# A change to a kernel

A Trainium2 kernel in raw Bass. Each change is traced through the code before it is run; then its result is given, and at the end why.

## The inputs

From the reference program:

~~~python
kernel_name = 'mk_xattn_ffn_d4_seqx_r8_31d0da'
~~~

The reference program's inputs, by name, type and shape:

~~~text
x: float32 [128, 64, 128]
ctx_768: float32 [128, 64, 96]
L0_xattn_Wq: float32 [128, 1024]
L0_xattn_Wk: float32 [96, 1024]
L0_xattn_Wv: float32 [96, 1024]
L0_xattn_Wo: float32 [1024, 128]
L0_xattn_bo: float32 [128]
L0_ffn_shared_w1: float32 [256, 128]
L0_ffn_shared_w2: float32 [128, 256]
L0_ffn_expert_w1: float32 [8, 256, 128]
L0_ffn_expert_w2: float32 [8, 128, 256]
L0_ffn_router_w: float32 [8, 128]
L0_ffn_ln_gamma: float32 [128]
L0_ffn_ln_beta: float32 [128]
L1_xattn_Wq: float32 [128, 128]
L1_xattn_bq: float32 [128]
L1_xattn_Wk: float32 [96, 128]
L1_xattn_bk: float32 [128]
L1_xattn_Wv: float32 [96, 128]
L1_xattn_bv: float32 [128]
L1_xattn_Wo: float32 [128, 128]
L1_xattn_bo: float32 [128]
L1_ffn_w1: float32 [128, 512]
L1_ffn_b1: float32 [512]
L1_ffn_w2: float32 [512, 128]
L1_ffn_b2: float32 [128]
L2_xattn_Wq: float32 [128, 1024]
L2_xattn_Wk: float32 [96, 1024]
L2_xattn_Wv: float32 [96, 1024]
L2_xattn_Wo: float32 [1024, 128]
L2_xattn_bo: float32 [128]
L2_ffn_m1: float32 [128, 64]
L2_ffn_m2: float32 [64, 8, 64]
L2_ffn_mb: float32 [8, 64]
L2_ffn_w1: float32 [128, 8, 64]
L2_ffn_w2: float32 [64, 8, 128]
L2_ffn_b2: float32 [128]
L3_xattn_w_q: float32 [128, 1024]
L3_xattn_w_k: float32 [96, 1024]
L3_xattn_w_v: float32 [96, 1024]
L3_xattn_w_out: float32 [1024, 128]
L3_xattn_b_out: float32 [128]
L3_ffn_gate_w: float32 [8, 128]
L3_ffn_experts_gate_up: float32 [8, 352, 128]
L3_ffn_experts_down: float32 [8, 128, 176]
L3_ffn_shared_gate_w: float32 [352, 128]
L3_ffn_shared_up_w: float32 [352, 128]
L3_ffn_shared_down_w: float32 [128, 352]
L3_ffn_shared_expert_gate_w: float32 [1, 128]
~~~

## The kernel

This version passes the check below. Parts that the changes do not touch are left out, as marked.

~~~python
from contextlib import ExitStack
import numpy as np
import concourse.bass as bass
from concourse import mybir
F32 = mybir.dt.float32
F32R = mybir.dt.float32r
ALU = mybir.AluOpType
ACT = mybir.ActivationFunctionType
AX = mybir.AxisListType
P = 128
D = 128
CTX = 96
SEQ = 64
NT = 64
G = 4
NG = NT // G
GT = G * P
EPS = 1e-5
class Core:
    def __init__(self, nc, ctx, dram):
        self.nc, self.dram = nc, dram
        def sb(name, shape, dt=F32):
            return ctx.enter_context(nc.sbuf_tensor(name, shape, dt))
# ... lines 24 to 27 left out
        self.xT = [sb(f"xT{s}", [P, GT]) for s in range(2)]
# ... lines 29 to 33 left out
        self.ident = sb("ident", [P, P])
# ... lines 35 to 37 left out
        self.psum = ctx.enter_context(nc.psum_tensor("bank", [P, 8, 512], F32))
        self.bank = [self.psum[:, i, :] for i in range(8)]
# ... lines 40 to 45 left out
    def sb(name, shape, dt=F32):
        return stack.enter_context(nc.sbuf_tensor(name, shape, dt))
    def sem(name):
        taken.append(nc.alloc_semaphore(name))
        return taken[-1]
# ... lines 51 to 54 left out
        last = nc.vector.tensor_scalar(c.xh[:, t, :], c.x[:, j * G + t, :], c.stats[:, j * G + t, 0:1],
                                       c.rstd[:, bass.ds(j * G + t, 1)], ALU.subtract, ALU.mult)
# ... lines 57 to 60 left out
        last = nc.tensor.transpose(bank[:, t * P:(t + 1) * P], c.xh[:, t, :], c.ident[:, :])
    last.then_inc(xt_done, 1)
def keep_transposed(nc, act, c, bank, j, slot, xt_done, xT_ready, affine=None):
    act.wait_ge(xt_done, j + 1)
    if affine is None:
        nc.scalar.activation(c.xT[slot][:, :], bank[:, :], ACT.Copy).then_inc(xT_ready, 1)
# ... lines 67 to 69 left out
def split_transposed(nc, dve, c, j, slot, xT_ready, xT_split):
    dve.wait_ge(xT_ready, j + 1)
    nc.vector.tensor_copy(c.xT_hi[slot][:, :], c.xT[slot][:, :]).then_inc(xT_split, 1)
# ... lines 73 to 90 left out
        last = nc.vector.bn_stats(c.bn[:, t, :], c.x[:, i * G + t, :])
# ... lines 92 to 95 left out
        last = nc.vector.bn_aggr(c.group_stats[:, t, :], c.bn[:, t, :])
# ... lines 97 to 99 left out
def load_stream(c):
    nc = c.nc
    with ExitStack() as st:
        _, sem = phase(nc, st)
# ... lines 104 to 106 left out
        with nc.Block() as block:
            @block.sync
            def _(sp):
# ... lines 110 to 112 left out
                sp.dma_start(c.ident[:, :], c.dram["ident"]).then_inc(ident_in, 16)
# ... lines 114 to 127 left out
class TokenScales:
    def __init__(self, c, tag, sb, sem, twice=False):
        self.c, self.twice = c, twice
        self.first = sb(f"first_rstd{tag}", [P, NT])
# ... lines 132 to 136 left out
    def compute(self, dve):
        c, vector = self.c, self.c.nc.vector
        r = c.rstd[:, 0:NT]
        count = [0]
        def link(ins):
            count[0] += 1
            ins.then_inc(self.chain, 1)
            dve.wait_ge(self.chain, count[0])
# ... lines 145 to 161 left out
class Softmax:
# ... lines 163 to 170 left out
        self.s_bank, self.pt_bank, self.o_bank = s_bank, c.bank[4], c.bank[7]
# ... lines 172 to 175 left out
    def start(self, pe):
        pe.sem_inc(self.S_done, 2)
        pe.sem_inc(self.O_done, 2)
        for free_at_first in (self.dA_kept, self.dB_kept, self.out_read):
            pe.sem_inc(free_at_first, 1)
# ... lines 181 to 202 left out
    def output(self, pe, i, k):
        self.wait_for_output(pe, i, k)
        for t in range(G):
            for h in range(2):
                last = self.c.nc.tensor.matmul(self.o_bank[:, t * D:(t + 1) * D], self.diag[:, k % 2, t, h, :],
                                               self.values[:, k % 2, t, h, :], start=(k == 0 and t == 0 and h == 0),
                                               stop=(k == self.KS - 1 and t == G - 1 and h == 1),
                                               skip_group_check=True)
        last.then_inc(self.O_done, 1)
    def keep_diag_first(self, act, i, k):
# ... lines 213 to 215 left out
        self.c.nc.scalar.activation(self.diag[0:SEQ, k % 2, :, :, 0:SEQ],
                                    self.pt_bank[0:SEQ, :].rearrange("p (t h q) -> p t h q", t=G, h=2),
                                    ACT.Copy).then_inc(self.dA_kept, 1)
# ... lines 219 to 233 left out
    def maxima(self, dve, i, k):
        dve.wait_ge(self.S_done, i * self.KS + k + 3)
        self.c.nc.vector.tensor_reduce(self.neg_max[:, k % 2, :],
                                       self.s_bank[k % len(self.s_bank)][:, :].rearrange("p (b q) -> p b q", b=8),
                                       axis=AX.X, op=ALU.max, negate=True).then_inc(self.max_ready, 1)
# ... lines 239 to 251 left out
        for slot in range(2):
# ... lines 253 to 255 left out
def split_context(nc, pool, c, ct, ct_hi, ct_lo, j, slot, turn, ct_in, ct_split):
    pool.wait_ge(ct_in[slot], 16 * (turn + 1))
# ... lines 258 to 262 left out
class Rotation:
# ... lines 264 to 266 left out
    def bank(self, step, fill):
        return self.banks[(2 * step + self.FILLS.index(fill)) % 4]
def wide_attention(c, tag, heads, dh, scale):
# ... lines 270 to 273 left out
    with ExitStack() as st:
        sb, sem0 = phase(nc, st)
        sem = lambda name: sem0(f"{name}_{tag}")
# ... lines 277 to 294 left out
        s_bank, o_bank = c.psum[:, 0:2, :], c.psum[:, 2:4, :]
        xt_bank = c.bank[0]
        w_in, bo_in, ct_in, ct_split = sem("w_in"), sem("bo_in"), [sem("ct_in0"), sem("ct_in1")], sem("ct_split")
# ... lines 298 to 318 left out
        with nc.Block() as block:
            @block.sync
            def _(sp):
                for dst, name in ((wv[:, :, :], "wv"), (wo[:, :, :], "wo"),
                                  (wq[:, :] if paired else wq[:, :, :], "wq"), (wk[:, :] if paired else wk[:, :, :], "wk")):
                    sp.dma_start(dst, dram[tag + name]).then_inc(w_in, 16)
# ... lines 325 to 327 left out
            def _(pool):
                for j in range(2):
                    split_context(nc, pool, c, ct, ct_hi, ct_lo, j, j, 0, ct_in, ct_split)
                def multiply(n, slot):
                    pool.wait_ge(inv_ready, n + 1)
                    nc.gpsimd.tensor_tensor(segments(prob[:, slot, :]), segments(prob[:, slot, :]),
                                            per_segment(inv[:, slot, :]), ALU.mult).then_inc(prob_ready, 1)
# ... lines 335 to 347 left out
            def _(pe):
                for always_free, n in ((Veven_kept, 2), (Vodd_kept, 2), (P_kept, 4), (T_kept, 4), (S_read, 1), (out_read, 1)):
                    pe.sem_inc(always_free, n)
                pe.wait_ge(w_in, 64)
# ... lines 352 to 397 left out
                def output(n, i, k, v_slot):
                    for s in range(4):
                        h = 2 * (s % 2) + s // 2 if paired else s
                        for u in range(2):
                            for b in range(2):
                                for t in range(2):
                                    last = nc.tensor.matmul(
                                        o_bank[b * SEQ:(b + 1) * SEQ, t, u * D:(u + 1) * D],
                                        probT[t * SEQ:(t + 1) * SEQ, 2 * s + u, b * SEQ:(b + 1) * SEQ],
                                        values[t * SEQ:(t + 1) * SEQ, v_slot, 2 * u + b, h, :],
                                        start=(k == 0 and s == 0 and u == 0), stop=(k == Q - 1 and s == 3 and u == 1),
                                        skip_group_check=True)
                    last.then_inc(O_done, 1)
# ... lines 411 to 477 left out
            def _(act):
                scales.roots(act)
                for r in range(rounds):
                    act.wait_ge(folded, r + 1)
                    hs = slice(r * 4, (r + 1) * 4)
                    if not paired:
                        nc.scalar.activation(A_hi[:, hs, :], c.bank[2 * r][:, 0:4 * K].rearrange("p (h k) -> p h k", h=4),
                                             ACT.Copy, scale=scale).then_inc(hi_kept, 1)
                    nc.scalar.activation(M_hi[:, hs, :], c.bank[2 * r + 1][0:K, :].rearrange("p (h d) -> p h d", h=4),
                                         ACT.Copy).then_inc(hi_kept, 1)
                if paired:
                    act.wait_ge(w_in, 64)
                    nc.scalar.activation(q_hi[:, :], wq[:, :], ACT.Copy).then_inc(hi_kept, 1)
                    nc.scalar.activation(k_hi[:, :], wk[:, :], ACT.Copy).then_inc(hi_kept, 1)
# ... lines 492 to 496 left out
                def keep_value(m, u, step):
                    act.wait_ge(V_done, 4 * m + u + 1)
                    nc.scalar.activation(values[:, step % 4, u, :, :].rearrange("p h d -> p (h d)"),
                                         rot.bank(step, f"V{u}")[:, :], ACT.Copy).then_inc(Veven_kept, 1)
                def keep_probs(n, half, step):
                    act.wait_ge(T_done, 2 * n + half + 1)
                    nc.scalar.activation(probT[:, 4 * half:4 * half + 4, :].rearrange("p s q -> p (s q)"),
                                         rot.bank(step, f"T{half}")[:, :], ACT.Copy).then_inc(T_kept, 1)
# ... lines 505 to 531 left out
            def _(dve):
# ... lines 533 to 535 left out
                for r in range(rounds):
                    hs = slice(r * 4, (r + 1) * 4)
                    if not paired:
                        dve.wait_ge(hi_kept, per * r + 1)
                        nc.vector.scalar_tensor_tensor(out=A_lo[:, hs, :].rearrange("p h k -> p (h k)"),
                                                       in0=c.bank[2 * r][:, 0:4 * K], scalar=scale,
                                                       in1=A_hi[:, hs, :].bitcast(F32).rearrange("p h k -> p (h k)"),
                                                       op0=ALU.mult, op1=ALU.subtract).then_inc(lo_kept, 1)
# ... lines 544 to 556 left out
                def maxima(n, prob_slot):
                    dve.wait_ge(S_done, n + 1)
                    nc.vector.tensor_reduce(neg_max[:, prob_slot, :], segments(s_bank.rearrange("p h c -> p (h c)")),
                                            axis=AX.X, op=ALU.max, negate=True).then_inc(max_ready, 1)
# ... lines 561 to 569 left out
                def keep_value(m, u, step):
                    dve.wait_ge(V_done, 4 * m + u + 1)
                    nc.vector.tensor_copy(values[:, step % 4, u, :, :].rearrange("p h d -> p (h d)"),
                                          rot.bank(step, f"V{u}")[:, :]).then_inc(Vodd_kept, 1)
# ... lines 574 to 611 left out
def narrow_attention(c, tag, heads, dh, scale):
# ... lines 613 to 616 left out
    with ExitStack() as st:
        sb, sem0 = phase(nc, st)
        sem = lambda name: sem0(f"{name}_{tag}")
# ... lines 620 to 632 left out
        m = Softmax(c, tag, heads, QF, [c.bank[b] for b in (1, 2, 3, 6)], sb, sem)
        xt_bank, qvy_bank = c.bank[0], c.bank[5]
        w_in, ct_in, ct_split, w_split = sem("w_in"), [sem("ct_in0"), sem("ct_in1")], sem("ct_split"), sem("w_split")
# ... lines 636 to 639 left out
        Y_done, sum_done = sem("Y_done"), sem("sum_done")
        x_done, bn_done, stats_done = (sem(n) for n in ("x_done", "bn_done", "stats_done"))
        loads = ((wq, "wq"), (wk, "wk"), (wv, "wv"), (wo, "wo"), (bq, "bq"), (bk, "bk"), (bv, "bv"), (bo, "bo"),
# ... lines 643 to 651 left out
        def before(i, k, lag):
            if k >= lag:
                return [(i, k - lag)]
            return [] if is_first(i) else [(i - 1, KS + k - lag)]
        scales = TokenScales(c, f"A{tag}", sb, sem)
        with nc.Block() as block:
            @block.sync
            def _(sp):
                for dst, name in loads:
                    sp.dma_start(dst[:, :], dram[tag + name]).then_inc(w_in, 16)
# ... lines 662 to 687 left out
            def _(pe):
                m.start(pe)
                pe.sem_inc(sum_done, 1)
                transpose_group(nc, pe, c, xt_bank, 0, xh_ready, xt_done)
                pe.wait_ge(w_in, 16 * len(loads))
# ... lines 693 to 709 left out
                def output(i, k):
                    pe.wait_ge(values_ready, 4 * (i * KS + k + 1))
                    m.wait_for_output(pe, i, k)
                    for t in range(G):
                        for h in range(2):
                            q0 = (k + h * KS) // QH * QF
                            last = nc.tensor.matmul(m.o_bank[q0:q0 + QF, t * P:(t + 1) * P], m.values[:, k % 2, t, h, :],
                                                    m.diag[:, k % 2, t, h, :], start=(k % QH == 0 and t == 0),
                                                    stop=(k % QH == QH - 1 and t == G - 1), skip_group_check=True)
                    last.then_inc(m.O_done, 1)
                def projection_out(i, more=True):
# ... lines 721 to 725 left out
                    last.then_inc(Y_done, 1)
# ... lines 727 to 731 left out
                def group(i, slot, turn):
                    first, more = is_first(i), turn is not None
# ... lines 734 to 761 left out
            def _(act):
                scales.roots(act)
                keep_transposed(nc, act, c, xt_bank, 0, 0, xt_done, xT_ready)
                act.wait_ge(w_in, 16 * len(loads))
                def keep_qk(j, slot):
# ... lines 767 to 769 left out
                    nc.scalar.activation(kT[slot][:, :], xt_bank[:, :], ACT.Identity, bias=bk[:, 0:1]).then_inc(k_kept, 1)
                def keep_out(i):
                    act.wait_ge(m.O_done, (i + 1) * KS + 2)
                    nc.scalar.activation(oT[:, :], m.o_bank[:, :], ACT.Copy).then_inc(m.out_read, 1)
                def group(i, slot, turn):
                    first, more = is_first(i), turn is not None
# ... lines 776 to 793 left out
            def _(dve):
                scales.compute(dve)
                normalise_group(nc, dve, c, 0, xh_ready, xt_done)
                dve.wait_ge(w_in, 16 * len(loads))
# ... lines 798 to 803 left out
                def keep_v(j, slot):
                    dve.wait_ge(V_done, j + 1)
                    nc.vector.tensor_tensor(v[slot][:, :, :], qvy_bank[:, :].rearrange("p (t f) -> p t f", t=G),
                                            bv[:, :].unsqueeze(1).to_broadcast([P, G, P]), ALU.add).then_inc(v_kept, 1)
# ... lines 808 to 814 left out
                def add_output(i):
                    dve.wait_ge(Y_done, i + 1)
# ... lines 817 to 826 left out
                def group(i, slot, turn):
                    first, more = is_first(i), turn is not None
# ... lines 829 to 858 left out
        self.engine, self.sem, self.base, self.per, self.n = engine, sem, i * per, per, 0
# ... lines 860 to 865 left out
class Experts:
    def __init__(self, c, tag, E, F, gated, paired, router_width, chain_length, norm_twice=False):
        self.norm_twice = norm_twice
        self.c, self.tag, self.E, self.F, self.gated, self.paired = c, tag, E, F, gated, paired
        self.R, self.chain_length = router_width, chain_length
# ... lines 871 to 875 left out
    def run(self, load_weights, prepare_dve, prepare_pool, prepare_pe, prepare_act, route, weights, affine, row_scale):
        c, tag, E, F, gated, R = self.c, self.tag, self.E, self.F, self.gated, self.R
        nc = c.nc
        C = self.C = self.first_chunk(E - 1) + 2
# ... lines 880 to 882 left out
        sb, sem = self.sb, self.sem
        h = sb(f"h{tag}", [F, NH, GT])
        silu = sb(f"silu{tag}", [F, NB, GT]) if gated else None
        logits = sb(f"logits{tag}", [P, G, R])
# ... lines 887 to 894 left out
        H_done, silu_done, h_ready, Y_done, Y_read, added, x_done = (
            sem(n) for n in ("H_done", "silu_done", "h_ready", "Y_done", "Y_read", "added", "x_done"))
# ... lines 897 to 902 left out
        scales = TokenScales(c, f"F{tag}", sb, sem, twice=self.norm_twice)
        with nc.Block() as block:
# ... lines 905 to 908 left out
            def _(pool):
                prepare_pool(pool)
                pool.sem_inc(Y_read, NY)
# ... lines 912 to 920 left out
            def _(pe):
                pe.sem_inc(h_ready, NB)
                if gated:
                    pe.sem_inc(silu_done, 2)
                transpose_group(nc, pe, c, xr_bank, 0, xh_ready, xt_done)
                prepare_pe(pe)
                def output(i, ex):
                    n = self.first_chunk(ex)
                    pe.wait_ge(h_ready, i * C + n + 2 + NB)
                    behind = 1 if E % 2 and ex == 0 else NY
                    pe.wait_ge(Y_read, i * E + ex - behind + 1 + NY)
                    for t in range(G):
                        for j in range(2):
                            last = nc.tensor.matmul(y_bank[ex % NY][:, t * D:(t + 1) * D],
                                                    h[:, (n + j) % NH, t * P:(t + 1) * P],
                                                    W2[:, 2 * ex + j, :], start=(t == 0 and j == 0),
                                                    stop=(t == G - 1 and j == 1), skip_group_check=True)
                    last.then_inc(Y_done, 1)
# ... lines 939 to 992 left out
            def _(dve):
# ... lines 994 to 997 left out
                def add(i, slot, ex):
                    dve.wait_ge(Y_done, i * E + ex + 1)
# ... lines 1000 to 1012 left out
                def group(i, slot, first):
# ... lines 1014 to 1023 left out
                    for n in range(C):
# ... lines 1025 to 1029 left out
                        if gated:
                            dve.wait_ge(silu_done, i * C + n + 3)
                            nc.vector.tensor_tensor(h[:, n % NH, :], up_bank[n % NB][0:F, :], silu[:, n % NB, :],
                                                    ALU.mult).then_inc(h_ready, 1)
# ... lines 1034 to 1067 left out
def ternary_moe(c):
    nc, dram = c.nc, c.dram
    E = 9
    x = Experts(c, "M0", E, P, False, False, 8, 10, norm_twice=True)
    with ExitStack() as st:
        x.sb, sem0 = phase(nc, st)
        x.sem = sem = lambda name: sem0(f"{name}_M0")
        sb = x.sb
        x.gates, x.top = sb("gatesM0", [P, 2, G, E]), sb("topM0", [P, G])
        order = sb("order8M0", [P, 8])
        probs, eq = sb("probsM0", [P, G, 8]), sb("eqM0", [P, G, 8])
        total, largest, key_max = sb("totalM0", [P, G]), sb("largestM0", [P, G]), sb("key_maxM0", [P, G])
# ... lines 1080 to 1084 left out
        w_in, wr_in = [sem("w1_in"), sem("w2_in")], sem("wr_in")
        batches = [range(n, min(n + 4, 2 * E)) for n in range(0, 2 * E, 4)]
        rounded, quant_ready, w_transposed, w_kept = sem("rounded"), sem("quant_ready"), sem("w_transposed"), sem("w_kept")
        def load_weights(sp):
            sp.dma_start(natural[0][:, :, :], dram["L0w1"]).then_inc(w_in[0], 16)
            sp.dma_start(natural[1][:, :, :], dram["L0w2"]).then_inc(w_in[1], 16)
            sp.dma_start(WR[:, :], dram["L0router"]).then_inc(wr_in, 16)
            sp.dma_start(affine[:, :], dram["L0affine"]).then_inc(wr_in, 16)
            sp.dma_start(order[:, :], dram["first8"]).then_inc(wr_in, 16)
        def prepare_dve(dve):
            count = [0]
            def link(ins):
                count[0] += 1
                ins.then_inc(rounded, 1)
                dve.wait_ge(rounded, count[0])
            for m, rows in ((0, 2 * E), (1, E)):
                dve.wait_ge(w_in[m], 16)
# ... lines 1102 to 1136 left out
        def prepare_act(act):
            for m, W in ((0, W1), (1, W2)):
                for b, chunks in enumerate(batches):
                    k = m * len(batches) + b
                    act.wait_ge(w_transposed, k + 1)
                    nc.scalar.activation(W[:, chunks.start:chunks.stop, :].rearrange("p n f -> p (n f)"),
                                         c.bank[k % 2][:, 0:len(chunks) * P], ACT.Copy).then_inc(w_kept, 1)
# ... lines 1144 to 1151 left out
def gated_moe(c):
    nc, dram = c.nc, c.dram
    E, F, C = 10, 120, 15
    x = Experts(c, "M3", E, F, True, True, 9, 20)
    with ExitStack() as st:
        x.sb, sem0 = phase(nc, st)
        x.sem = sem = lambda name: sem0(f"{name}_M3")
        sb = x.sb
        x.gates, x.top = sb("gatesM3", [P, 2, G, E]), sb("topM3", [P, G])
        order = sb("order8M3", [P, 8])
        probs, eq = sb("probsM3", [P, G, 8]), sb("eqM3", [P, G, 8])
        sigmoid = sb("sigmoid", [P, G])
        rest, eq2 = sb("restM3", [P, G, 8]), sb("eq2M3", [P, G, 8])
        total, largest, key_max = sb("totalM3", [P, G]), sb("largestM3", [P, G]), sb("key_maxM3", [P, G])
# ... lines 1166 to 1169 left out
        w_in, stored = sem("w_in"), sem("stored")
        def load_weights(sp):
            for dst, name in ((WR[:, :], "L3router"), (order[:, :], "first8"), (W1[:, :, :], "L3gate"),
                              (U1[:, :, :], "L3up"), (W2[:, :, :], "L3down")):
                sp.dma_start(dst, dram[name]).then_inc(w_in, 16)
# ... lines 1175 to 1179 left out
        def route(nc, ch, e, slot):
# ... lines 1181 to 1184 left out
            ] + softmax8(nc, ch, e, probs, total) + first_of_largest(
                nc, ch, probs, order, largest, eq, key_max) + [
                lambda: ch.link(nc.vector.scalar_tensor_tensor(out=rest[:, :, :], in0=eq[:, :, :], scalar=-2.0,
                                                               in1=probs[:, :, :], op0=ALU.mult, op1=ALU.add)),
            ] + first_of_largest(nc, ch, rest, order, largest, eq2, key_max) + [
                lambda: ch.link(nc.vector.tensor_tensor(eq[:, :, :], eq[:, :, :], eq2[:, :, :], ALU.add)),
                lambda: ch.link(nc.vector.tensor_tensor(x.gates[:, slot, :, 2:10], eq[:, :, :], probs[:, :, :],
                                                        ALU.mult)),
            ]
        def prepare_dve(dve):
            dve.wait_ge(w_in, 80)
# ... lines 1196 to 1205 left out
def piecewise_ffn(c):
    nc, dram = c.nc, c.dram
    N, LAG = 4, 3
    with ExitStack() as st:
        sb, sem0 = phase(nc, st)
        sem = lambda name: sem0(f"{name}_P1")
        w1, b1, w2, b2 = sb("pw1", [P, N * P]), sb("pb1", [P, N]), sb("pw2", [P, N, D]), sb("pb2", [P, D])
        shift = sb("pshift", [P, 3])
        hb, u, X, rest = (sb(n, [P, 2, GT]) for n in ("phb", "pu", "pX", "prest"))
        G0, G1, part, h = (sb(n, [P, N, GT]) for n in ("pG0", "pG1", "ppart", "ph"))
        y = sb("py", [P, G, D])
        h_bank, o_bank, xt_bank = c.bank[0:2], c.bank[4:6], c.bank[6]
        w_in, shift_set = sem("w_in"), sem("shift_set")
# ... lines 1219 to 1225 left out
        def before(i, n, lag):
            return (i, n - lag) if n >= lag else (i - 1, N + n - lag)
        scales = TokenScales(c, "P1", sb, sem)
        with nc.Block() as block:
            @block.sync
            def _(sp):
                for dst, name in ((w1[:, :], "L1w1"), (b1[:, :], "L1b1"), (w2[:, :, :], "L1w2"), (b2[:, :], "L1b2")):
                    sp.dma_start(dst, dram[name]).then_inc(w_in, 16)
            @block.gpsimd
            def _(pool):
# ... lines 1236 to 1238 left out
                with pool.Fori(0, NG) as i:
                    for n in range(N):
# ... lines 1241 to 1246 left out
                        nc.gpsimd.tensor_tensor(G1[:, n, :], G1[:, n, :], part[:, n, :], ALU.mult)\
                            .then_inc(product_ready, 1)
            @block.tensor
            def _(pe):
                for two_free in (hb_ready, u_ready, part_ready, out_read):
                    pe.sem_inc(two_free, 2)
                pe.sem_inc(sum_ready, N)
                pe.sem_inc(O_done, N)
                transpose_group(nc, pe, c, xt_bank, 0, xh_ready, xt_done)
                pe.wait_ge(w_in, 64)
                def hidden(i, n, slot):
                    if n == 0:
                        pe.wait_ge(xT_ready, i + 1)
                    pe.wait_ge(hb_ready, i * N + n + 1)
                    nc.tensor.matmul(h_bank[n % 2][:, :], w1[:, n * P:(n + 1) * P], c.xT[slot][:, :],
                                     start=True, stop=True).then_inc(H_done, 1)
                def output(i, n, slot):
                    pe.wait_ge(h_ready, i * N + n + 1)
                    if n == 0:
                        pe.wait_ge(out_read, i + 1)
                    for t in range(G):
                        last = nc.tensor.matmul(o_bank[slot][:, t * D:(t + 1) * D], h[:, n, t * P:(t + 1) * P],
                                                w2[:, n, :], start=(t == 0 and n == 0),
                                                stop=(t == G - 1 and n == N - 1), skip_group_check=True)
                    last.then_inc(O_done, 1)
                def group(i, slot, first):
                    for n in range(N):
                        if n < N - 2:
                            hidden(i, n + 2, slot)
                        else:
                            hidden(i + 1, n + 2 - N, 1 - slot)
                        if n == 1:
                            transpose_group(nc, pe, c, xt_bank, i + 1, xh_ready, xt_done)
                        if n >= LAG or not first:
                            output(*before(i, n, LAG), slot if n >= LAG else 1 - slot)
                hidden(0, 0, 0)
                hidden(0, 1, 0)
                sweep(pe, group)
                for n in range(N - LAG, N):
                    output(NG - 1, n, 1)
            @block.scalar
            def _(act):
                scales.roots(act)
                keep_transposed(nc, act, c, xt_bank, 0, 0, xt_done, xT_ready)
                act.wait_ge(shift_set, 3)
                act.wait_ge(w_in, 64)
# ... lines 1293 to 1297 left out
                def look_up(i, n):
# ... lines 1299 to 1301 left out
                    nc.scalar.activation(G0[:, n, :], X[:, n % 2, :], ACT.Gelu, bias=shift[:, 0:1])
                    nc.scalar.activation(G1[:, n, :], X[:, n % 2, :], ACT.Gelu, bias=shift[:, 1:2]).then_inc(knots, 1)
# ... lines 1304 to 1306 left out
                def group(i, slot, first):
                    for n in range(N):
# ... lines 1309 to 1312 left out
                        if n == 1:
                            keep_transposed(nc, act, c, xt_bank, i + 1, 1 - slot, xt_done, xT_ready)
                        if n or not first:
                            look_up(*before(i, n, 1))
# ... lines 1317 to 1320 left out
            def _(dve):
                scales.compute(dve)
                normalise_group(nc, dve, c, 0, xh_ready, xt_done)
                dve.wait_ge(w_in, 64)
# ... lines 1325 to 1327 left out
                def knot(i, n):
                    dve.wait_ge(u_ready, i * N + n + 3)
                    dve.wait_ge(part_ready, i * N + n + 1)
                    nc.vector.tensor_scalar(X[:, n % 2, :], u[:, n % 2, :], -GRID - 0.125 + 1.0 / 512, QUARTER,
                                            ALU.add, ALU.add).then_inc(X_ready, 1)
                def distance(i, n):
                    dve.wait_ge(X_ready, i * N + n + 1)
                    nc.vector.scalar_tensor_tensor(out=rest[:, n % 2, :], in0=X[:, n % 2, :], scalar=QUARTER,
# ... lines 1336 to 1345 left out
                def add_output(i, slot):
                    ch = Chain(dve, chain, i, 2)
                    dve.wait_ge(O_done, (i + 1) * N + N)
                    nc.vector.tensor_tensor(y[:, :, :], o_bank[slot][:, :].rearrange("p (t d) -> p t d", t=G),
                                            b2[:, :].unsqueeze(1).to_broadcast([P, G, D]), ALU.add).then_inc(out_read, 1)
# ... lines 1351 to 1355 left out
                def group(i, slot, first):
                    for n in range(N):
                        older = n >= LAG or not first
                        rounded_sum(i, n)
                        if older:
                            interpolated(*before(i, n, LAG))
                        knot(i, n)
                        if older:
                            rounded(*before(i, n, LAG))
# ... lines 1365 to 1367 left out
                        if n == N - 1 and not first:
                            add_output(i - 1, 1 - slot)
                            take_stats(nc, dve, c, i - 1, bn_done, stats_done)
                sweep(dve, group)
                for n in range(N - LAG, N):
                    interpolated(NG - 1, n)
                    rounded(NG - 1, n)
                add_output(NG - 1, 1)
                take_stats(nc, dve, c, NG - 1, bn_done, stats_done)
def masked_ffn(c):
    nc, dram = c.nc, c.dram
    DL, F, PARTS = 64, 512, 8
    with ExitStack() as st:
        sb, sem0 = phase(nc, st)
# ... lines 1382 to 1404 stand in the diff
        with nc.Block() as block:
            @block.sync
            def _(sp):
                for dst, name in loads:
                    sp.dma_start(dst, dram[name]).then_inc(w_in, 16)
            @block.gpsimd
# ... lines 1411 to 1456 stand in the diff
                        last = nc.tensor.matmul(o_bank[:, t * D:(t + 1) * D], chosenT[:, t % 2, f * P:(f + 1) * P],
                                                w2[:, f, :], start=(t == 0 and f == 0), stop=(t == G - 1 and f == 3),
                                                skip_group_check=True)
                    last.then_inc(Y_done, 1)
# ... lines 1461 to 1482 stand in the diff
                scales.roots(act)
                def keep_low_rank(i, slot):
# ... lines 1485 to 1504 stand in the diff
                normalise_group(nc, dve, c, 0, xh_ready, xt_done)
# ... lines 1506 to 1536 stand in the diff
                def finish(i):
                    dve.wait_ge(sum_done, i + 2)
                    xg = c.x[:, bass.ts(i, G), :]
                    nc.vector.tensor_tensor(xg, xg, b2[:, :].unsqueeze(1).to_broadcast([P, G, D]), ALU.add)\
                        .then_inc(x_done, 1)
                    dve.wait_ge(x_done, i + 1)
                    take_stats(nc, dve, c, i, bn_done, stats_done)
# ... lines 1544 to 1565 stand in the diff
    nc = c.nc
    with ExitStack() as st:
        _, sem = phase(nc, st)
        stored = sem("stored")
        with nc.Block() as block:
            @block.sync
            def _(sp):
                for q in range(4):
                    s = slice(q * NT // 4, (q + 1) * NT // 4)
                    sp.dma_start(c.dram["out"][:, s, :], c.x[:, s, :]).then_inc(stored, 16)
                sp.wait_ge(stored, 64)
ATTENTIONS = {
    "L0": dict(heads=8, dh=128, scale=128.0 ** -0.5),
    "L1": dict(heads=16, dh=8, scale=8.0 ** -0.5),
# ... lines 1580 to 1583 left out
def build(nc, dram, only=None):
# ... lines 1585 to 1592 left out
        if only not in (None, "fL3"):
            store_stream(c)
def lay_out(inp):
    a = {k: np.asarray(v) for k, v in inp.items()}
    o = {
# ... lines 1598 to 1600 left out
        "ident": np.eye(P, dtype=np.float32),
    }
    names = {"L0": "Wq Wk Wv Wo bo", "L1": "Wq Wk Wv Wo bo", "L2": "Wq Wk Wv Wo bo", "L3": "w_q w_k w_v w_out b_out"}
    for layer, cfg in ATTENTIONS.items():
        wq, wk, wv, wo, bo = (a[f"{layer}_xattn_{n}"] for n in names[layer].split())
        h, dh = cfg["heads"], cfg["dh"]
        o[f"{layer}bo"] = np.broadcast_to(bo, (P, D))
        if layer == "L1":
            o["L1wq"], o["L1wk"], o["L1wv"], o["L1wo"] = wq, wk, wv, wo
            o["L1bq"], o["L1bk"] = a["L1_xattn_bq"][:, None], a["L1_xattn_bk"][:, None]
            o["L1bv"] = np.broadcast_to(a["L1_xattn_bv"], (P, P))
            o["L1mask"] = np.repeat(np.eye(h, dtype=np.float32) * np.float32(cfg["scale"]), dh, axis=0)
# ... lines 1613 to 1617 left out
    w1 = np.concatenate([a["L0_ffn_shared_w1"][None], a["L0_ffn_expert_w1"]])
    w2 = np.concatenate([a["L0_ffn_shared_w2"][None], a["L0_ffn_expert_w2"]])
    o["L0w1"] = w1.reshape(18, P, D).transpose(1, 0, 2)
    o["L0w2"] = w2.transpose(1, 0, 2).reshape(D, 18, P)
    o["L0router"] = a["L0_ffn_router_w"].T
    o["L0affine"] = np.stack([a["L0_ffn_ln_gamma"], a["L0_ffn_ln_beta"]], 1)
    o["first8"] = np.broadcast_to(np.arange(8, 0, -1, dtype=np.float32), (P, 8))
    o["L1w1"] = a["L1_ffn_w1"]
    o["L1b1"] = a["L1_ffn_b1"].reshape(4, P).T
    o["L1w2"] = a["L1_ffn_w2"].reshape(4, P, D).transpose(1, 0, 2)
    o["L1b2"] = np.broadcast_to(a["L1_ffn_b2"], (P, D))
    o["L2m1"] = a["L2_ffn_m1"]
    o["L2m2"] = np.concatenate([a["L2_ffn_m2"].reshape(64, 512), a["L2_ffn_mb"].reshape(1, 512)])
# ... lines 1631 to 1637 stand in the diff
        return np.pad(rows, ((0, 0), (0, 8), (0, 0))).reshape(15, 120, D).transpose(2, 0, 1)
    o["L3gate"] = chunks(a["L3_ffn_shared_gate_w"], gu[:, 0])
    o["L3up"] = chunks(a["L3_ffn_shared_up_w"], gu[:, 1])
    down = np.concatenate([a["L3_ffn_shared_down_w"].T, a["L3_ffn_experts_down"].transpose(0, 2, 1).reshape(-1, D)])
    down = down.reshape(5, 2, 176, D)
    blocks = np.zeros((5, 2, 240, D), np.float32)
    blocks[:, 0, 0:176] = down[:, 0]
    blocks[:, 1, 56:232] = down[:, 1]
    o["L3down"] = blocks.reshape(20, 120, D).transpose(1, 0, 2)
    o["L3router"] = np.concatenate([a["L3_ffn_gate_w"], a["L3_ffn_shared_expert_gate_w"]]).T
    return {k: np.ascontiguousarray(v) for k, v in o.items()}
def kernel(**inputs):
    import concourse.bacc as bacc
# ... lines 1651 to 1658 left out
~~~

## The check

Each version is built for the chip and then run in the instruction-level simulator with its race detector on. The run must end, and the outputs must be finite and agree with the reference within bounds. A version can fail by a data race, a semaphore race, a deadlock, NaN or inf, wrong values, a read of memory that it has not written, or a refusal by the build. The simulator fills memory that was never written with NaN and refuses most reads of bytes that still belong to an earlier tile.

## Change 1, to the kernel above

~~~diff
--- before.py
+++ after.py
@@ -1382,23 +1382,26 @@
         sem = lambda name: sem0(f"{name}_K2")
         m1, m2, w1, w2, b2 = (sb("m1", [P, DL]), sb("m2", [DL + 1, F]), sb("kw1", [P, F]), sb("kw2", [P, G, D]),
                               sb("kb2", [P, D]))
-        order = sb("order64", [P, F // PARTS])
+        triangle, earlier = sb("triangle", [P, P]), sb("earlier", [P, P], F32R)
         lr = [sb(f"lr{s}", [DL + 1, GT]) for s in range(2)]
         eq = sb("eq", [P, 2, PARTS, F // PARTS])
-        largest, key_max = sb("klargest", [P, 2, PARTS]), sb("kkey_max", [P, 2, PARTS])
-        chosen, chosenT = sb("chosen", [P, 2, F]), sb("chosenT", [P, 2, F])
-        lr_bank, mask_bank, mid_bank, cT_bank, o_bank, xt_bank = (c.bank[0], c.bank[1:3], c.bank[3:5], c.bank[5],
-                                                                  c.bank[6], c.bank[7])
-        w_in, ones_set = sem("w_in"), sem("ones_set")
+        largest = sb("klargest", [P, 2, PARTS])
+        eqT = sb("eqT", [P, 2, F], F32R)
+        relu, first_mark, chosenT = sb("krelu", [P, 2, F]), sb("first_mark", [P, 2, F]), sb("chosenT", [P, 2, F])
+        mask_bank, mid_bank, eqT_bank, count_bank, o_bank, xt_bank = (c.bank[0:2], c.bank[2:4], c.bank[4], c.bank[5],
+                                                                      c.bank[6], c.bank[7])
+        lr_bank = xt_bank
+        w_in, ones_set, triangle_kept = sem("w_in"), sem("ones_set"), sem("triangle_kept")
         xh_ready, xt_done, xT_ready = sem("xh_ready"), sem("xt_done"), sem("xT_ready")
         lr_done, lr_ready = sem("lr_done"), sem("lr_ready")
-        mask_done, mid_done, largest_ready, eq_ready, key_ready, key_max_ready, picked, chosen_ready = (
-            sem(n) for n in ("mask_done", "mid_done", "largest_ready", "eq_ready", "key_ready", "key_max_ready", "picked",
-                             "chosen_ready"))
-        cT_done, cT_ready, Y_done = sem("cT_done"), sem("cT_ready"), sem("Y_done")
+        mask_done, mid_done, turned, count_done, Y_done = (
+            sem(n) for n in ("mask_done", "mid_done", "turned", "count_done", "Y_done"))
+        eqT_kept, relu_ready = sem("eqT_kept"), sem("relu_ready")
+        largest_ready, eq_ready, first_ready, chosen_ready = (
+            sem(n) for n in ("largest_ready", "eq_ready", "first_ready", "chosen_ready"))
         x_done, sum_done, bn_done, stats_done = sem("x_done"), sem("sum_done"), sem("bn_done"), sem("stats_done")
         loads = ((m1[:, :], "L2m1"), (m2[:, :], "L2m2"), (w1[:, :], "L2w1"), (w2[:, :, :], "L2w2"), (b2[:, :], "L2b2"),
-                 (order[:, :], "first64"))
+                 (triangle[:, :], "before64"))
         def before(i, t, lag):
             return (i, t - lag) if t >= lag else (i - 1, G + t - lag)
         scales = TokenScales(c, "K2", sb, sem)
@@ -1411,46 +1414,58 @@
             def _(pool):
                 for s in range(2):
                     nc.gpsimd.memset(lr[s][DL:DL + 1, :], 1.0).then_inc(ones_set, 1)
-                pool.wait_ge(w_in, 16 * len(loads))
+                def choose(i, t):
+                    n = i * G + t
+                    pool.wait_ge(first_ready, n + 2)
+                    pool.wait_ge(relu_ready, n + 1)
+                    pool.wait_ge(Y_done, n + 1)
+                    nc.gpsimd.tensor_tensor(chosenT[:, t % 2, :], first_mark[:, t % 2, :], relu[:, t % 2, :], ALU.mult)\
+                        .then_inc(chosen_ready, 1)
                 with pool.Fori(0, NG) as i:
                     for t in range(G):
-                        pool.wait_ge(eq_ready, i * G + t + 3)
-                        nc.gpsimd.tensor_tensor(eq[:, t % 2, :, :], eq[:, t % 2, :, :],
-                                                order[:, :].unsqueeze(1).to_broadcast([P, PARTS, F // PARTS]), ALU.mult)\
-                            .then_inc(key_ready, 1)
+                        choose(i, t)
             @block.tensor
             def _(pe):
-                for two_free in (eq_ready, chosen_ready, cT_done):
+                for two_free in (eq_ready, chosen_ready, Y_done):
                     pe.sem_inc(two_free, 2)
-                pe.sem_inc(cT_ready, 1)
+                pe.sem_inc(eqT_kept, 1)
+                pe.sem_inc(first_ready, 1)
+                pe.sem_inc(relu_ready, 2)
                 pe.sem_inc(sum_done, 1)
                 transpose_group(nc, pe, c, xt_bank, 0, xh_ready, xt_done)
                 pe.wait_ge(w_in, 16 * len(loads))
                 pe.wait_ge(ones_set, 2)
+                pe.wait_ge(triangle_kept, 1)
                 def low_rank(i, slot):
                     pe.wait_ge(xT_ready, i + 1)
                     nc.tensor.matmul(lr_bank[0:DL, :], m1[:, :], c.xT[slot][:, :], start=True, stop=True)\
                         .then_inc(lr_done, 1)
-                def products(i, t, slot):
-                    n = i * G + t
+                def logits(i, t, slot):
                     if t == 0:
                         pe.wait_ge(lr_ready, i + 1)
-                    pe.wait_ge(eq_ready, n + 1)
+                    pe.wait_ge(eq_ready, i * G + t + 1)
                     nc.tensor.matmul(mask_bank[t % 2][:, :], lr[slot][:, t * P:(t + 1) * P], m2[:, :],
                                      start=True, stop=True).then_inc(mask_done, 1)
-                    pe.wait_ge(chosen_ready, n + 1)
-                    nc.tensor.matmul(mid_bank[t % 2][:, :], c.xT[slot][:, t * P:(t + 1) * P], w1[:, :],
-                                     start=True, stop=True).then_inc(mid_done, 1)
                 def turn(i, t):
-                    n = i * G + t
-                    pe.wait_ge(chosen_ready, n + 3)
-                    pe.wait_ge(cT_ready, n + 1)
+                    pe.wait_ge(eq_ready, i * G + t + 3)
+                    pe.wait_ge(eqT_kept, i * G + t + 1)
+                    marks = eq[:, t % 2, :, :].rearrange("p j y -> p (j y)")
                     for f in range(4):
-                        last = nc.tensor.transpose(cT_bank[:, f * P:(f + 1) * P], chosen[:, t % 2, f * P:(f + 1) * P],
-                                                   c.ident[:, :])
-                    last.then_inc(cT_done, 1)
+                        last = nc.tensor.transpose(eqT_bank[:, f * P:(f + 1) * P], marks[:, f * P:(f + 1) * P], c.ident[:, :])
+                    last.then_inc(turned, 1)
+                def hidden(i, t, slot):
+                    pe.wait_ge(relu_ready, i * G + t + 1)
+                    for f in range(4):
+                        last = nc.tensor.matmul(mid_bank[t % 2][:, f * P:(f + 1) * P], w1[:, f * P:(f + 1) * P],
+                                                c.xT[slot][:, t * P:(t + 1) * P], start=True, stop=True)
+                    last.then_inc(mid_done, 1)
+                def count(i, t):
+                    pe.wait_ge(eqT_kept, i * G + t + 2)
+                    pe.wait_ge(first_ready, i * G + t + 1)
+                    nc.tensor.matmul(count_bank[:, :], earlier[:, :], eqT[:, t % 2, :], start=True, stop=True)\
+                        .then_inc(count_done, 1)
                 def output(i, t):
-                    pe.wait_ge(cT_ready, i * G + t + 2)
+                    pe.wait_ge(chosen_ready, i * G + t + 3)
                     if t == 0:
                         pe.wait_ge(sum_done, i + 1)
                     for f in range(4):
@@ -1461,22 +1476,28 @@
                 def group(i, slot, first):
                     for t in range(G):
                         if t < G - 1:
-                            products(i, t + 1, slot)
+                            logits(i, t + 1, slot)
                         else:
-                            products(i + 1, 0, 1 - slot)
-                        if t >= 2 or not first:
-                            output(*before(i, t, 2))
+                            logits(i + 1, 0, 1 - slot)
                         if t >= 1 or not first:
                             turn(*before(i, t, 1))
+                            hidden(*before(i, t, 1), slot if t >= 1 else 1 - slot)
+                        if t >= 3 or not first:
+                            output(*before(i, t, 3))
+                        if t >= 1 or not first:
+                            count(*before(i, t, 1))
                         if t == 0:
                             transpose_group(nc, pe, c, xt_bank, i + 1, xh_ready, xt_done)
                         if t == 1:
                             low_rank(i + 1, 1 - slot)
                 low_rank(0, 0)
-                products(0, 0, 0)
+                logits(0, 0, 0)
                 sweep(pe, group)
+                turn(NG - 1, G - 1)
+                hidden(NG - 1, G - 1, 1)
+                output(NG - 1, G - 3)
+                count(NG - 1, G - 1)
                 output(NG - 1, G - 2)
-                turn(NG - 1, G - 1)
                 output(NG - 1, G - 1)
             @block.scalar
             def _(act):
@@ -1485,20 +1506,28 @@
                     act.wait_ge(lr_done, i + 1)
                     nc.scalar.activation(lr[slot][0:DL, :], lr_bank[0:DL, :], ACT.Copy).then_inc(lr_ready, 1)
                 def keep_turned(i, t):
-                    act.wait_ge(cT_done, i * G + t + 3)
-                    nc.scalar.activation(chosenT[:, t % 2, :], cT_bank[:, :], ACT.Copy).then_inc(cT_ready, 1)
+                    act.wait_ge(turned, i * G + t + 1)
+                    nc.scalar.activation(eqT[:, t % 2, :], eqT_bank[:, :], ACT.Copy).then_inc(eqT_kept, 1)
+                def keep_relu(i, t):
+                    act.wait_ge(mid_done, i * G + t + 1)
+                    act.wait_ge(chosen_ready, i * G + t + 1)
+                    nc.scalar.activation(relu[:, t % 2, :], mid_bank[t % 2][:, :], ACT.Relu).then_inc(relu_ready, 1)
                 def group(i, slot, first):
                     for t in range(G):
                         if t >= 1 or not first:
                             keep_turned(*before(i, t, 1))
+                            keep_relu(*before(i, t, 1))
                         if t == 0:
                             keep_transposed(nc, act, c, xt_bank, i + 1, 1 - slot, xt_done, xT_ready)
                         if t == 1:
                             keep_low_rank(i + 1, 1 - slot)
+                act.wait_ge(w_in, 16 * len(loads))
+                nc.scalar.activation(earlier[:, :], triangle[:, :], ACT.Copy).then_inc(triangle_kept, 1)
                 keep_transposed(nc, act, c, xt_bank, 0, 0, xt_done, xT_ready)
                 keep_low_rank(0, 0)
                 sweep(act, group)
                 keep_turned(NG - 1, G - 1)
+                keep_relu(NG - 1, G - 1)
             @block.vector
             def _(dve):
                 scales.compute(dve)
@@ -1506,31 +1535,25 @@
                 dve.wait_ge(w_in, 16 * len(loads))
                 def per_part(a):
                     return a.unsqueeze(2).to_broadcast([P, PARTS, F // PARTS])
-                def logits(t):
+                def of_parts(t):
                     return mask_bank[t % 2][:, :].rearrange("p (j y) -> p j y", j=PARTS)
                 def find_largest(i, t):
                     dve.wait_ge(mask_done, i * G + t + 1)
-                    nc.vector.reduce_max(largest[:, t % 2, :], logits(t), AX.X).then_inc(largest_ready, 1)
+                    nc.vector.reduce_max(largest[:, t % 2, :], of_parts(t), AX.X).then_inc(largest_ready, 1)
                 def mark_largest(i, t):
                     dve.wait_ge(largest_ready, i * G + t + 1)
-                    nc.vector.tensor_tensor(eq[:, t % 2, :, :], logits(t), per_part(largest[:, t % 2, :]), ALU.is_equal)\
+                    if t >= 2 or not isinstance(i, int) or i >= 1:
+                        dve.wait_ge(turned, i * G + t - 1)
+                    nc.vector.tensor_tensor(eq[:, t % 2, :, :], of_parts(t), per_part(largest[:, t % 2, :]), ALU.is_equal)\
                         .then_inc(eq_ready, 1)
-                def find_key(i, t):
-                    dve.wait_ge(key_ready, i * G + t + 1)
-                    nc.vector.reduce_max(key_max[:, t % 2, :], eq[:, t % 2, :, :], AX.X).then_inc(key_max_ready, 1)
-                def mark_key(i, t):
-                    dve.wait_ge(key_max_ready, i * G + t + 1)
-                    nc.vector.tensor_tensor(eq[:, t % 2, :, :], eq[:, t % 2, :, :], per_part(key_max[:, t % 2, :]),
-                                            ALU.is_equal).then_inc(picked, 1)
-                def choose(i, t):
-                    dve.wait_ge(cT_done, i * G + t + 1)
-                    dve.wait_ge(mid_done, i * G + t + 1)
-                    dve.wait_ge(picked, i * G + t + 1)
-                    nc.vector.scalar_tensor_tensor(out=chosen[:, t % 2, :], in0=mid_bank[t % 2][:, :], scalar=0.0,
-                                                   in1=eq[:, t % 2, :, :].rearrange("p j y -> p (j y)"), op0=ALU.max,
-                                                   op1=ALU.mult).then_inc(chosen_ready, 1)
+                def keep_first(i, t):
+                    dve.wait_ge(count_done, i * G + t + 1)
+                    dve.wait_ge(chosen_ready, i * G + t + 1)
+                    nc.vector.scalar_tensor_tensor(out=first_mark[:, t % 2, :], in0=count_bank[:, :], scalar=0.0,
+                                                   in1=eqT[:, t % 2, :].bitcast(F32), op0=ALU.is_equal, op1=ALU.mult)\
+                        .then_inc(first_ready, 1)
                 def add_output(i):
-                    dve.wait_ge(Y_done, (i + 1) * G)
+                    dve.wait_ge(Y_done, (i + 1) * G + 2)
                     xg = c.x[:, bass.ts(i, G), :]
                     nc.vector.tensor_tensor(xg, o_bank[:, :].rearrange("p (t d) -> p t d", t=G), xg, ALU.add)\
                         .then_inc(sum_done, 1)
@@ -1544,22 +1567,17 @@
                 def group(i, slot, first):
                     for t in range(G):
                         find_largest(i, t)
-                        if t >= 1 or not first:
-                            find_key(*before(i, t, 1))
+                        if t >= 2 or not first:
+                            keep_first(*before(i, t, 2))
                         mark_largest(i, t)
-                        if t >= 1 or not first:
-                            mark_key(*before(i, t, 1))
-                            choose(*before(i, t, 1))
                         if t == 0:
                             normalise_group(nc, dve, c, i + 1, xh_ready, xt_done)
-                        if t == 2 and not first:
+                        if t == 3 and not first:
                             add_output(i - 1)
-                        if t == 3 and not first:
                             finish(i - 1)
                 sweep(dve, group)
-                find_key(NG - 1, G - 1)
-                mark_key(NG - 1, G - 1)
-                choose(NG - 1, G - 1)
+                keep_first(NG - 1, G - 2)
+                keep_first(NG - 1, G - 1)
                 add_output(NG - 1)
                 finish(NG - 1)
 def store_stream(c):
@@ -1631,7 +1649,7 @@
     o["L2w1"] = a["L2_ffn_w1"].reshape(D, 512)
     o["L2w2"] = a["L2_ffn_w2"].transpose(1, 0, 2).reshape(4, P, D).transpose(1, 0, 2)
     o["L2b2"] = np.broadcast_to(a["L2_ffn_b2"], (P, D))
-    o["first64"] = np.broadcast_to(np.arange(64, 0, -1, dtype=np.float32), (P, 64))
+    o["before64"] = np.kron(np.eye(2, dtype=np.float32), np.triu(np.ones((64, 64), np.float32), 1))
     gu = a["L3_ffn_experts_gate_up"].reshape(8, 2, 176, D)
     def chunks(shared, routed):
         rows = np.concatenate([shared, routed.reshape(-1, D)]).reshape(5, 352, D)
~~~

### Trace

1. Hunks in the diff's order.
- Allocation: `order` goes; `triangle`, `earlier` (F32R), `eqT` (F32R), `relu` and `first_mark` come; `chosenT` stays. Banks: mask 0-1, mid 2-3, eqT 4, count 5, o 6, xt 7, with `lr_bank = xt_bank`. New semaphores include `turned`, `count_done`, `eqT_kept`, `relu_ready` and `first_ready`.
- Pool: the key multiply goes; `choose` multiplies `first_mark` by `relu` into `chosenT`.
- PE: presets change; `logits`, `turn`, `hidden` and `count` replace `products` and the old `turn`; `output` lags by 3.
- ACT: `keep_turned` now fills `eqT`; `keep_relu` is new; `earlier` is copied once.
- DVE: the key search goes; `keep_first` is new; `mark_largest` gains a wait on `turned`; `add_output` moves to t == 3.
- `lay_out`: "first64" becomes "before64".

2. Arithmetic. `hidden` computes `w1[:, f*P:...]` transposed times 128 tokens, giving [feature in chunk f, token]. `turn` puts the marks in the same layout, [feature, token] at column f*P. `earlier[k, m]` is 1 for k < m inside each 64 block, so `count` is the number of earlier marks in the same part (512/8 = 64). `is_equal` 0.0 times `eqT` keeps the first mark. Zeros and ones stay exact. `output` takes `chosenT` chunks as the stationary operand, as before. The layout agrees.

3. Operand legality. `choose` on Pool has three SBUF operands, which meets the Trainium skill's PSUM page, where GpSimd cannot touch PSUM. `keep_first` has one PSUM tensor input and one SBUF input, within that page's limit of one. `count` writes 512 fp32, one bank. The four `start=True` matmuls in `hidden` write disjoint columns and accumulate nothing, so cleared bits do no harm. `earlier` is written by ACT after `act.wait_ge(w_in, 16 * len(loads))`, and PE waits for `triangle_kept`. The SBUF total cannot be formed from the printed lines.

4. Shared bank 7: can `low_rank` or a transpose overwrite unread data? `low_rank(i+1)` waits `xT_ready` i+2, so ACT has read the transposes. The next `transpose_group(i+2)` follows `logits(i+1, 0)` on PE, which waits `lr_ready` i+2, so ACT has read `lr_bank`. Both directions close.

5. PE waits, with n = 4i + t.
- `logits`: `eq_ready` starts at 2 and must reach n+1, so n-1 marks are done and mark n-2 has left the mask bank.
- `turn`: `eq_ready` n+3 means mark n is done; `eqT_kept` starts at 1 and n+1 means keep n-1 is done.
- `hidden`: `relu_ready` starts at 2; n+1 means n-1 relus done, so relu n-2 has left that mid bank.
- `count`: `eqT_kept` n+2 means keep n is done; `first_ready` starts at 1 and n+1 means first n-1 is done.
- `output`: `chosen_ready` starts at 2; n+3 means choice n is done.
These offsets fit the presets.

6. Slot reuse. `eqT` slot n is rewritten by keep n, after turn n. On PE, count n-1 stands before turn n and waits `first_ready` n, which is n-1 firsts, hence first n-2; count n-2 is also earlier on PE, whose matmuls complete in order by the Trainium skill's TensorE page. `eq` is rewritten by mark n after `turned` n-1, so turn n-2 is done. `keep_relu` waits `chosen_ready` n+1, so choice n-2 has read that slot; `keep_first` waits the same. `choose` waits `Y_done` n+1 over a preset of 2, so output n-2 has read `chosenT`. All write-after-read orders hold.

7. Does each input of `choose` arrive? The lines are `pool.wait_ge(first_ready, n + 2)`, `pool.wait_ge(relu_ready, n + 1)` and `pool.wait_ge(Y_done, n + 1)`. `first_ready` starts at 1, so n+2 requires n+1 firsts, and first n is in. `relu_ready` is preset by `pe.sem_inc(relu_ready, 2)`, so relu n is in only at n+3. At n = 0 the wait is for 1, and the preset alone meets it. At n = 10 it is for 11, which nine relus meet (0 to 8), while slot 0 needs relu 10. At n = 63 it is for 64, met by relus 0 to 61.

8. Could another path order relu n before choice n? First n waits `count_done` n+1. Count n waits keep n, which on ACT stands before `keep_relu(n)`: `keep_turned(...)` then `keep_relu(...)`. Hidden n precedes count n on PE, but that orders only the matmul that feeds relu n, not the ACT write.
On DVE, `keep_first(n)` follows `find_largest(n+2)`, which needs logits n+2. That matmul opens PE step n+1, before hidden n is even issued; the steps before it wait no later than `relu_ready` n in hidden n-1. `output(n-2)`, between hidden n and count n, waits for choice n-2 only.
For the trip whose logits begin a group, `lr_ready` follows a relu on ACT, but that covers only particular trips. For n = 0: first 0 needs logits 2 and count 0, and neither needs relu 0. No general path exists.

9. So relu n on ACT, `nc.scalar.activation(relu[:, t % 2, :], mid_bank[t % 2][:, :], ACT.Relu)`, and the Pool read of `relu[:, t % 2, :]` are unordered. The two engines run independent queues, and the Trainium skill's architecture page calls unsynchronised access to the same memory a real hazard. At n = 0 the slot could even be unwritten. In practice ACT has about one count matmul plus one DVE operation of slack, so the values may well come out right, yet the order is missing on every schedule.

10. Remaining places. Progress: `add_output(i-1)` at DVE t == 3 waits `Y_done` 4i+2, meaning output 4i-1, which PE issues at t == 2 after choice 4i-1, whose first is at DVE t == 1. `output(i, 0)` at PE t == 3 needs that sum, and DVE's earlier work needs only PE t == 2. No cycle appears. `xT` slot 1-slot is rewritten after the transposes that follow hidden 4i-1 on PE. The tail drains turn, hidden and count 63 and outputs 61, 62 and 63 in a satisfiable order.

11. Weighing: layout, banks, the other waits and progress hold. The single fault is the `relu_ready` threshold in `choose`, two short of the preset, which leaves the ACT write and the Pool read of `relu` unordered. A NaN or wrong values would need an unlucky schedule; the missing order is certain. The forecast is a data race on `relu`.

Verdict before the run: it fails with a data race (chance of passing: 4 in 100).

### Result

The version failed with a data race.

~~~text
RaceCondition: Single-core race (core 0)
READ(krelu) without proper synchronization with prior op WRITE(krelu) which is Activation instruction #2742, but this READ is only synchronized with Activation instructions through #2741.
Prior Instruction I-12272 : ACT Activation wait:S[chosen_ready_K2]>=1 out=[dt.float32@krelu_set:[[1024, 128], [1, 512]]] in=[dt.float32@bank_set+1024:[[4096, 128], [1, 512]], 0, 1, 0] func=ActivationFunctionType.Relu  update:S[relu_ready_K2]++1
Current Instruction I-11786 :  PL TensorTensor wait:S[Y_done_K2]>=R[Pool_tmp_11782] out=[dt.float32@chosenT_set:[[1024, 128], [1, 512]]] in=[dt.float32@first_mark_set:[[1024, 128], [1, 512]], dt.float32@krelu_set:[[1024, 128], [1, 512]]] op=AluOpType.mult  update:S[chosen_ready_K2]++1
~~~

## Trying a fix

Step 7 found this fault: `choose` waits for `relu_ready` n + 1 over a preset of 2. The message's WRITE(krelu), Activation #2742, waits `chosen_ready_K2` >= 1, so it is relu 0; the Pool read is ordered only through #2741. Relu n needs n + 3.

~~~diff
--- before.py
+++ after.py
@@ -1418,5 +1418,5 @@
                     n = i * G + t
                     pool.wait_ge(first_ready, n + 2)
-                    pool.wait_ge(relu_ready, n + 1)
+                    pool.wait_ge(relu_ready, n + 3)
                     pool.wait_ge(Y_done, n + 1)
                     nc.gpsimd.tensor_tensor(chosenT[:, t % 2, :], first_mark[:, t % 2, :], relu[:, t % 2, :], ALU.mult)\
~~~

With the preset of 2, n + 3 counts relus 0 to n, so choice n follows the write it reads. The last choice asks for 66, exactly 2 + 64. Relu n itself needs only choice n-2 and hidden n, so no cycle arises. The other presets and slot reuses recount correctly. What remains is a second fault hidden behind the first, in left-out lines or in space, rounding or a semaphore order; the risk looks modest. Chance of passing: 90 in 100.

The patched version passed the check.

The run confirms that `n + 3` cures the race and that the check finds no second fault; the patched version was not run on a chip. It adds only the needed order: choice n can no longer start before relu n. The forecast's "needs only choice n-2 and hidden n" is too narrow: `keep_turned` stands first on ACT, yet no cycle follows. Calling `keep_relu` before `keep_turned`, tail included, is another place, untested.

## Why change 1 failed

The rule comes from the code's own count: a wait for data on a preset semaphore must add the preset, unless another path already orders that write. Before the change DVE's `choose` read the mid bank itself behind `mid_done`, which has no preset.

A chip would be exposed too: its engines run in parallel and synchronize only through semaphores. Pool could multiply by a slot that is unwritten or two tiles old; how often was not tested.

The trace in hindsight. The forecast was right. Steps 7 and 8 decided it: the threshold guarantees n-1 relus, and no other path reaches relu n.

One clause of step 8 is false: "that covers only particular trips". `keep_low_rank` at t == 1 follows relu 4i, and the logits 4i+4 it frees are first needed by first 4i+2, so relu n itself is covered on no trip. Its "waits for choice n-2 only" is also incomplete: at t == 0 `output` waits `pe.wait_ge(sum_done, i + 1)` too, though that sum needs no relu n either. Its "`keep_first(n)` follows `find_largest(n+2)`" holds only to n = 61: the tail calls firsts 62 and 63 with no such search before them, which gives no path to relu n either.

The slack in step 9 is a guess. The patched version settles the doubts on bank 7, the other thresholds, progress and the unsummed SBUF space as far as the simulator and build go.

To carry over. When a wait for data is on a semaphore that starts with free-slot presets, subtract the preset to see which producer trip each threshold guarantees. Then check whether another wait reaches that very write or only the instruction before it on the same engine.
